# Graph attention followed by a top-2 mixture-of-experts feed-forward layer

A Trainium2 kernel in raw Bass, and a series of changes to it. Each change is traced through the code, then its result is given.

The kernel first runs attention over pairs of 128-row tiles: PE does the projections, scores and context, the Scalar engine evacuates PSUM and takes exponentials, the Vector engine does normalisation statistics, masking and routing, and Pool does small arithmetic and scatters rows by indirect DMA into per-expert regions in DRAM. A second loop handles NB blocks of 256 rows, each with one expert: SP loads the rows and the first layer's weights, PE and the Scalar engine run the two layers, the Vector engine adds the second bias and normalises, and Pool scatters the results back. A last loop weights the two expert outputs of each row by their gates and adds them to the residual. Block buffers rotate two or four deep, except the single `ve3`, and `xgT`, `h1T`, `yb` and `yo` are views of the adjacency buffer `ad`. Each engine has its own instruction stream, and explicit semaphore counts order the streams and also dependent instructions on one engine.

## The inputs

The reference program's inputs, by name, type and shape:

~~~text
x: float32 [128, 64, 256]
adj: float32 [128, 64, 64]
L0_gnn_Wq: float32 [256, 256]
L0_gnn_bq: float32 [256]
L0_gnn_Wk: float32 [256, 256]
L0_gnn_bk: float32 [256]
L0_gnn_Wv: float32 [256, 256]
L0_gnn_bv: float32 [256]
L0_gnn_Wo: float32 [256, 256]
L0_gnn_bo: float32 [256]
L0_ffn_Wg: float32 [256, 8]
L0_ffn_W1: float32 [8, 256, 256]
L0_ffn_b1: float32 [8, 256]
L0_ffn_W2: float32 [8, 256, 256]
L0_ffn_b2: float32 [8, 256]
L0_ffn_gamma: float32 [8, 256]
L0_ffn_beta: float32 [8, 256]
~~~

## The kernel

This version passes the check below. Parts that the changes do not touch are left out, as marked.

~~~python
import concourse.bass as bass
from concourse import mybir
from contextlib import ExitStack
def gnn_moe_kernel(nc, x, adj, Wq, bq, Wk, bk, Wv, bv, Wo, bo, Wg, W1, b1, W2, b2, gamma, beta, out):
    F32 = mybir.dt.float32
    BF16 = mybir.dt.bfloat16
    I32 = mybir.dt.int32
    U32 = mybir.dt.uint32
    ALU = mybir.AluOpType
    ACT = mybir.ActivationFunctionType
    AX = mybir.AxisListType.X
    ds = bass.ds
    P = 128
    B, S, D = x.shape
    E, _, HID = W1.shape
    T = B * S
    TILES = T // P
    PAIRS = TILES // 2
    KC = D // P
    HEADS = 8
    HD = D // HEADS
    HPC = P // HD
    SCALE = float(HD) ** -0.5
    EPS = 1e-5
    TOPK = 2
    BLK = 256
    BH = BLK // P
    CAP = T + BLK
    IDLE = E * CAP
    ROWS = IDLE + BLK
    NB = TOPK * T // BLK + E
    ROW = D + 1
    NOWHERE = TOPK * T
    RB = 4
    ROUTE = 9
    PLACE = 4
    TABLE_STEPS = 15
# ... lines 38 to 40 left out
    rows_dram = nc.dram_tensor("expert_rows", (ROWS, ROW), F32).ap()
    y_dram = nc.dram_tensor("expert_out", (TOPK * T, D), F32).ap()
    y_tiles = y_dram.rearrange("(s t p) d -> p s t d", s=TOPK, p=P)
    ctx = ExitStack()
    with ctx:
        def sb(name, shape, dt=F32):
            return ctx.enter_context(nc.sbuf_tensor(name, shape, dt))
        def sem(name):
            return ctx.enter_context(nc.semaphore(name))
        ident = sb("ident", [P, P])
        before = sb("before", [P, P], BF16)
        ones = sb("ones", [P, P], BF16)
        half_neg = sb("half_neg", [P, 2])
        eps = sb("eps", [P, 2])
        two_pairs = sb("two_pairs", [P, 4], I32)
        expert_no = sb("expert_no", [P, E])
        region = sb("region", [P, E])
        wT = sb("wT", [P, 4, KC, D])
        wg = sb("wg", [P, KC, E])
        bq_c = sb("bq_c", [P, KC])
        bk_c = sb("bk_c", [P, KC])
# ... lines 62 to 114 left out
        ends = sb("ends", [1, E])
        blk_no = sb("blk_no", [1, NB])
        past = sb("past", [1, NB, E])
        past_n = sb("past_n", [1, NB, E])
        exp_f = sb("exp_f", [1, NB])
        skip = sb("skip", [1, NB])
        start_f = sb("start_f", [1, NB])
        start_t = sb("start_t", [1, NB], I32)
        exp_t = sb("exp_t", [1, NB], I32)
        pad = sb("pad", [P, BH, ROW])
        xg = [sb(f"xg{i}", [P, BH, ROW]) for i in range(RB)]
        w1 = [sb(f"w1_{i}", [P, KC, HID]) for i in range(2)]
        xgT, h1T, yb, yo = ([ad[:, (2 * n + i) * 2 * D:(2 * n + i + 1) * 2 * D].rearrange("p (a d) -> p a d", a=2)
                             for i in range(2)] for n in range(4))
        stat3 = [sb(f"stat3_{i}", [P, BH, 6]) for i in range(2)]
        mv3 = [sb(f"mv3_{i}", [P, BH, 2]) for i in range(2)]
        ve3 = sb("ve3", [P, BH])
        rstd3 = [sb(f"rstd3_{i}", [P, BH]) for i in range(2)]
        wn = [w1[0], w1[1]] + [g[:, :, :].rearrange("p a c -> p (a c)")[:, 0:KC * D].rearrange("p (c e) -> p c e", c=KC)
                               for g in xg[0:2]]
        bank = [ctx.enter_context(nc.psum_tensor(f"bank{i}", [P, 512], F32)) for i in range(8)]
        bT, bQ, bK, bV, bS0, bS1, bP0, bP1 = bank
        bS = [bS0, bS1]
        bP = [bP0, bP1]
        LT = 2 * P
        RK = LT + 2 * E
# ... lines 141 to 200 left out
        gates_steps = sem("gates_steps")
        pads_out = sem("pads_out")
        xg_in = [sem(f"xg_in{i}") for i in range(RB)]
        w1_in = [sem(f"w1_in{i}") for i in range(2)]
        xg_turned = sem("xg_turned")
        xgT_ready = sem("xgT_ready")
        h1_done = sem("h1_done")
        h1T_ready = sem("h1T_ready")
        y_done = sem("y_done")
        yb_ready = sem("yb_ready")
        ln3_stats = sem("ln3_stats")
        ln3_var = sem("ln3_var")
        ln3_eps = sem("ln3_eps")
        ln3_rstd = sem("ln3_rstd")
        y_norm = sem("y_norm")
        y_scaled = sem("y_scaled")
        yo_ready = sem("yo_ready")
        y_out = [sem(f"y_out{i}") for i in range(RB)]
        yc_in = [sem(f"yc_in{i}") for i in range(2)]
        added0 = sem("added0")
        added1 = sem("added1")
        out_done = sem("out_done")
        def pairs(eng, body):
            body(0, 0, 0, True, False)
            with eng.Fori(0, (PAIRS - 2) // 2) as i:
                body(i * 2 + 1, i, 1, False, False)
                body(i * 2 + 2, i + 1, 0, False, False)
            body(PAIRS - 1, (PAIRS - 1) // 2, (PAIRS - 1) % 2, False, True)
        def blocks(eng, body):
            for i in range(RB):
                body(i, 0, i)
            with eng.Fori(1, NB // RB - 1) as q:
                for r in range(RB):
                    body(q * RB + r, q, r)
            for i in range(NB - RB, NB):
                body(i, NB // RB - 1, i % RB)
        passed = {}
        def wait_apart(eng, signal, value):
            if eng.engine not in passed:
                passed[eng.engine] = sem(f"passed_{len(passed)}")
            eng.wait_ge(signal, value)
            eng.sem_inc(passed[eng.engine], 1)
        block = ctx.enter_context(nc.Block())
        @block.sync
        def _(sp):
            def load_pair(p, half, par):
                if not (isinstance(p, int) and p < 2):
                    sp.wait_ge(x_in[par], half * 32)
                sp.dma_start(xr[:, ds(p * (2 * D), 2 * D)].rearrange("p (t d) -> p t d", d=D),
                             xt[:, ds(p * 2, 2), :]).then_inc(x_in[par], 16)
                sp.dma_start(ad[:, ds(p * (2 * S), 2 * S)].rearrange("p (t k) -> p t k", k=S),
                             adjt[:, ds(p * 2, 2), :]).then_inc(x_in[par], 16)
            load_pair(0, 0, 0)
            for i, w in enumerate((Wq, Wk, Wv, Wo)):
                sp.dma_start(wn[i][:, :, :], w.rearrange("(c p) e -> p c e", p=P)).then_inc(w_natural, 16)
            load_pair(1, 0, 1)
            def swap_v(p, par):
                sp.wait_ge(v_ready, p + 1)
                for to, at in ((0, S), (S, 0)):
                    sp.dma_start(vs[par][to:to + S, :, :], vn[par][at:at + S, :, :]).then_inc(v_swapped[par], 16)
            swap_v(0, 0)
            load_pair(2, 1, 0)
# ... lines 263 to 269 left out
            swap_v(PAIRS - 1, 1)
            sp.wait_ge(consts_all, 1)
            sp.wait_ge(table, 2)
            sp.wait_ge(rows_out[0], 32 * TOPK * (PAIRS // 2))
            sp.wait_ge(rows_out[1], 32 * TOPK * (PAIRS // 2))
            for e in range(E + 1):
                at = sp.value_load(first_pad[0:1, e:e + 1], min_val=0, max_val=IDLE)
                sp.dma_start(rows_dram[ds(at, BLK), :].rearrange("(a p) c -> p a c", p=P), pad[:, :, :])\
                    .then_inc(pads_out, 16)
            sp.wait_ge(pads_out, 16 * (E + 1))
            sp.wait_ge(table, TABLE_STEPS)
            def load_block(i, q, r):
                at = sp.value_load(start_t[0:1, ds(i, 1)], min_val=0, max_val=IDLE)
                if not (isinstance(i, int) and i < RB):
                    sp.wait_ge(y_out[r], q * (16 * BH))
                sp.dma_start(xg[r][:, :, :], rows_dram[ds(at, BLK), :].rearrange("(a p) c -> p a c", p=P))\
                    .then_inc(xg_in[r], 16)
                ex = sp.value_load(exp_t[0:1, ds(i, 1)], min_val=0, max_val=E - 1)
                if not (isinstance(i, int) and i < 2):
                    sp.wait_ge(h1_done, i - 1)
                sp.dma_start(w1[r % 2][:, :, :], W1.rearrange("e (c p) h -> p (e c) h", p=P)[:, ds(ex * KC, KC), :])\
                    .then_inc(w1_in[r % 2], 16)
            blocks(sp, load_block)
            for r in range(RB):
                sp.wait_ge(y_out[r], 16 * BH * (NB // RB))
            yc = [xgT[0], h1T[0]], [xgT[1], h1T[1]]
            def load_out(p, half, par):
                if not (isinstance(p, int) and p < 2):
                    sp.wait_ge(added1, (p - 1) * 2)
                for s in range(TOPK):
                    sp.dma_start(yc[par][s][:, :, :], y_tiles[:, s, ds(p * 2, 2), :]).then_inc(yc_in[par], 16)
            def store(p):
                sp.wait_ge(added1, p * 2 + 2)
                sp.dma_start(ot[:, ds(p * 2, 2), :],
                             xr[:, ds(p * (2 * D), 2 * D)].rearrange("p (t d) -> p t d", d=D)).then_inc(out_done, 16)
            load_out(0, 0, 0)
            load_out(1, 0, 1)
            with sp.Fori(0, (PAIRS - 2) // 2) as i:
                for k in range(2):
                    store(i * 2 + k)
                    load_out(i * 2 + (2 + k), i + 1, k)
            store(PAIRS - 2)
            store(PAIRS - 1)
            sp.wait_ge(out_done, 16 * PAIRS)
        @block.gpsimd
        def _(pool):
            steps = [0]
            def step(ins):
                steps[0] += 1
                ins.then_inc(pool_steps, 1)
                pool.wait_ge(pool_steps, steps[0])
            step(nc.gpsimd.memset(half_neg[:, :], -0.5))
            step(nc.gpsimd.memset(eps[:, :], EPS))
            step(nc.gpsimd.memset(two_pairs[:, :], 4 * P))
            step(nc.gpsimd.memset(ident[:, :], 0.0))
            nc.gpsimd.affine_select(out=ident[:, :], in_=ident[:, :], compare_op=ALU.not_equal, fill=1.0, base=0,
                                    pattern=[[-1, P]], channel_multiplier=1).then_inc(consts, 1)
            def ln1(p):
                pool.wait_ge(ln1_var, p * 2 + 2)
                nc.gpsimd.tensor_tensor(ve[:, :], mv[:, :, 1], eps[:, :], ALU.add).then_inc(ln1_eps, 1)
                pool.wait_ge(ln1_eps, p + 1)
                nc.gpsimd.tensor_tensor(rstd[:, :], ve[:, :], half_neg[:, :], ALU.pow).then_inc(ln1_rstd, 1)
            ln1(0)
            step(nc.gpsimd.memset(kd[:, :], 0.0))
            step(nc.gpsimd.memset(ones[:, :], 1.0))
            step(nc.gpsimd.memset(before[:, :], 1.0))
            step(nc.gpsimd.affine_select(out=before[:, :], in_=before[:, :], compare_op=ALU.is_gt, fill=0.0, base=0,
                                         pattern=[[1, P]], channel_multiplier=-1))
# ... lines 338 to 342 left out
            for i in range(2):
                nc.gpsimd.iota(rw[i][:, :, :, D:ROW].bitcast(I32), pattern=[[P, 2], [T, TOPK], [0, 1]],
                               base=(i - 2) * 2 * P, channel_multiplier=1).then_inc(dst_ready, 1)
            step(nc.gpsimd.memset(pad[:, :, 0:D], 0.0))
            step(nc.gpsimd.memset(pad[:, :, D:ROW].bitcast(I32), NOWHERE))
            nc.gpsimd.memset(first_pad[:, :], IDLE).then_inc(consts_all, 1)
            ln1(1)
            def ln2(p):
                pool.wait_ge(ln2_var, p * 2 + 2)
                nc.gpsimd.tensor_tensor(ve2[:, :], mv2[:, :, 1], eps[:, :], ALU.add).then_inc(ln2_eps, 1)
                pool.wait_ge(ln2_eps, p + 1)
                nc.gpsimd.tensor_tensor(rstd2[:, :], ve2[:, :], half_neg[:, :], ALU.pow).then_inc(ln2_rstd, 1)
            def scatter(p, half, par):
                pool.wait_ge(pos_ready, p + 1)
                wait_apart(pool, rows_ready, (p + 1) * 4)
                for j in range(2):
                    for s in range(TOPK):
                        nc.gpsimd.indirect_dma_start(rows_dram, bass.IndirectOffsetOnAxis(ap=pos[par][:, j, s:s + 1], axis=0),
                                                     rw[par][:, j, s, :], None).then_inc(rows_out[par], 16)
            def next_dst(p, half, par):
                if isinstance(p, int) and p < 2:
                    pool.wait_ge(dst_ready, 2)
                else:
                    pool.wait_ge(rows_out[par], half * (32 * TOPK))
                v = rw[par][:, :, :, D].bitcast(I32)
                nc.gpsimd.tensor_tensor(v, v, two_pairs[:, :].rearrange("p (j s) -> p j s", j=2), ALU.add)\
                    .then_inc(dst_ready, 1)
            def body(p, half, par, ahead=True):
                pool.wait_ge(h_ready, p * 2 + 2)
                for j in range(2):
                    xj = xr[:, ds(p * (2 * D) + j * D, D)]
                    nc.gpsimd.tensor_tensor(xj, xj, bo_r[:, :], ALU.add).then_inc(xb_ready, 1)
                if not (isinstance(p, int) and p == 0):
                    next_dst(p - 1, half - 1 + par, 1 - par)
                    ln2(p - 1)
                for j in range(2):
                    pool.wait_ge(row_rsum, p * 2 + j + 1)
                    nc.gpsimd.tensor_tensor(pr[j][:, :, :], pr[j][:, :, :],
                                            rsum[:, j, :].unsqueeze(2).broadcast_to([P, HEADS, S]), ALU.mult)\
                        .then_inc(probs_ready, 1)
                if ahead:
                    ln1(p + 2)
                if not (isinstance(p, int) and p < 2):
                    scatter(p - 2, half - 1, par)
            pool.wait_ge(weights_in, 16 * 5)
            body(0, 0, 0)
            body(1, 0, 1)
            with pool.Fori(0, (PAIRS - 4) // 2) as i:
                for k in range(2):
                    body(i * 2 + (2 + k), i + 1, k)
            for p in (PAIRS - 2, PAIRS - 1):
                body(p, p // 2, p % 2, ahead=False)
            scatter(PAIRS - 2, (PAIRS - 2) // 2, 0)
            next_dst(PAIRS - 1, (PAIRS - 1) // 2, 1)
            ln2(PAIRS - 1)
            scatter(PAIRS - 1, (PAIRS - 1) // 2, 1)
            def ln3(i, r):
                if not (isinstance(i, int) and i == 0):
                    pool.wait_ge(ln3_rstd, i)
                pool.wait_ge(ln3_var, i * 2 + 2)
                nc.gpsimd.tensor_tensor(ve3[:, :], mv3[r % 2][:, :, 1], eps[:, 0:BH], ALU.add).then_inc(ln3_eps, 1)
                pool.wait_ge(ln3_eps, i + 1)
                nc.gpsimd.tensor_tensor(rstd3[r % 2][:, :], ve3[:, :], half_neg[:, 0:BH], ALU.pow).then_inc(ln3_rstd, 1)
            def put(i, r):
                wait_apart(pool, yo_ready, i + 1)
                for a in range(BH):
                    nc.gpsimd.indirect_dma_start(
                        y_dram, bass.IndirectOffsetOnAxis(ap=xg[r][:, a, D:ROW].bitcast(U32), axis=0),
                        yo[r % 2][:, a, :], None, bounds_check=NOWHERE - 1, oob_is_err=False).then_inc(y_out[r], 16)
            def blk(i, q, r):
                ln3(i, r)
                if not (isinstance(i, int) and i == 0):
                    put(i - 1, (r - 1) % RB)
            blocks(pool, blk)
            put(NB - 1, (NB - 1) % RB)
        @block.scalar
        def _(act):
# ... lines 420 to 436 left out
            def evac_h(p):
                act.wait_ge(h_turned, p + 1)
                nc.scalar.copy(hT[:, :, :], bT[:, :].rearrange("p (c t) -> p c t", c=KC)).then_inc(hT_ready, 1)
            def evac_q(p):
                act.wait_ge(q_done, p + 1)
                for c in range(KC):
                    nc.scalar.activation(qT[:, c, :], bQ[:, c * 2 * P:(c + 1) * 2 * P], ACT.Identity,
                                         bias=bq_c[:, c:c + 1]).then_inc(qT_ready, 1)
            def evac_k(p):
                act.wait_ge(k_done, p + 1)
                kv = kd[:, :].rearrange("p (c g r k) -> p c g r k", c=KC, g=4, r=HPC)
                for c in range(KC):
                    for r in range(HPC):
                        rows = slice(r * HD, (r + 1) * HD)
                        nc.scalar.activation(kv[rows, c, :, r, :],
                                             bK[rows, c * 2 * P:(c + 1) * 2 * P].rearrange("p (g k) -> p g k", g=4),
                                             ACT.Identity, bias=bk_c[rows, c:c + 1]).then_inc(kd_ready, 1)
            def exps(p, j, first):
                act.wait_ge(shifted, p * 2 + j + 1)
                if not first:
                    act.wait_ge(probs_turned, p * 2 + j - 1)
                nc.scalar.activation(pr[j][:, :, :], sm[j][:, :, :], ACT.Exp).then_inc(exp_done, 1)
            def evac_h2(p):
                act.wait_ge(h2_turned, p + 1)
                nc.scalar.copy(h2T[:, :, :], bT[:, :].rearrange("p (c t) -> p c t", c=KC)).then_inc(h2T_ready, 1)
            def evac_lgT(p):
                act.wait_ge(lgT_done, p + 1)
                nc.scalar.copy(lgT[:, :], bT[0:E, 0:2 * P]).then_inc(lgT_ready, 1)
            def evac_pT(p, j):
                act.wait_ge(probs_turned, p * 2 + j + 1)
                nc.scalar.copy(pT[j][:, :, :], bP[j][:, :].rearrange("p (g q) -> p g q", q=P)).then_inc(pT_ready, 1)
            def evac_c(p, j):
                act.wait_ge(ctx_done, p * 2 + j + 1)
                nc.scalar.copy(cT[j][:, :, :], bP[j][:, 0:KC * P].rearrange("p (c q) -> p c q", c=KC)).then_inc(cT_ready, 1)
# ... lines 471 to 474 left out
            evac_k(0)
            def body(p, half, par, first, last):
                if not last:
                    evac_h(p + 1)
                exps(p, 0, first)
                exps(p, 1, first)
                if not last:
                    evac_q(p + 1)
                    evac_k(p + 1)
                evac_pT(p, 0)
                if not first:
                    evac_h2(p - 1)
                evac_pT(p, 1)
                evac_c(p, 0)
                if not first:
                    evac_lgT(p - 1)
                evac_c(p, 1)
# ... lines 492 to 498 left out
            def evac_x(i, r):
                act.wait_ge(xg_turned, i + 1)
                nc.scalar.copy(xgT[r % 2][:, :, :], bank[r % 2][:, :].rearrange("p (c t) -> p c t", c=KC)).then_inc(xgT_ready, 1)
            def relu(i, r):
                ex = act.value_load(exp_t[0:1, ds(i, 1)], min_val=0, max_val=E - 1)
                act.wait_ge(h1_done, i + 1)
                for c in range(KC):
                    nc.scalar.activation(h1T[r % 2][:, c, :], bank[2 + r % 2][:, c * BLK:(c + 1) * BLK], ACT.Relu,
                                         bias=b1_c[:, ds(ex * KC + c, 1)]).then_inc(h1T_ready, 1)
# ... lines 508 to 510 left out
            def blk(i, q, r):
                if not (isinstance(i, int) and i + 1 >= NB):
                    relu(i + 1, (r + 1) % RB)
                if not (isinstance(i, int) and i + 2 >= NB):
                    evac_x(i + 2, (r + 2) % RB)
            blocks(act, blk)
        @block.vector
        def _(dve):
            def ln_stats(xj, st, mvj, j, stats, var, n):
                nc.vector.bn_stats(st[:, j, :], xj).then_inc(stats, 1)
            def ln1_a(p, half, par):
                wait_apart(dve, x_in[par], half * 32 + 32)
                for j in range(2):
                    nc.vector.bn_stats(stat[:, j, :], xr[:, ds(p * (2 * D) + j * D, D)]).then_inc(ln1_stats, 1)
                for j in range(2):
                    wait_apart(dve, ln1_stats, p * 2 + j + 1)
                    nc.vector.bn_aggr(mv[:, j, :], stat[:, j, :]).then_inc(ln1_var, 1)
            def ln1_b(p):
                if not (isinstance(p, int) and p == 0):
                    dve.wait_ge(h_turned, p)
                dve.wait_ge(ln1_rstd, p + 1)
                for j in range(2):
                    nc.vector.tensor_scalar(hn[:, j, :], xr[:, ds(p * (2 * D) + j * D, D)], mv[:, j, 0:1],
                                            rstd[:, j:j + 1], ALU.subtract, ALU.mult).then_inc(h_ready, 1)
            def evac_v(p, par):
                dve.wait_ge(v_done, p + 1)
                nc.vector.tensor_tensor(vn[par][:, :, :], bV[:, :].rearrange("p (t d) -> p t d", t=2),
                                        bv_r[:, :].unsqueeze(1).broadcast_to([P, 2, D]), ALU.add).then_inc(v_ready, 1)
            def residual(p):
                for j in range(2):
                    dve.wait_ge(o_done, p * 2 + j + 1)
                    if j == 0:
                        dve.wait_ge(xb_ready, p * 2 + 2)
                    xj = xr[:, ds(p * (2 * D) + j * D, D)]
                    nc.vector.tensor_tensor(xj, bP[j][:, KC * P:], xj, ALU.add).then_inc(res_ready, 1)
            def mask_scores(p, j):
                dve.wait_ge(scores_done, p * 2 + j + 1)
                aj = ad[:, ds(p * (2 * S) + j * S, S)]
                nc.vector.scalar_tensor_tensor(out=sm[j][:, :, :], in0=bS[j][:, :].rearrange("p (h k) -> p h k", k=S),
                                               scalar=2.0 * SCALE, in1=aj.unsqueeze(1).broadcast_to([P, HEADS, S]),
                                               op0=ALU.mult, op1=ALU.mult).then_inc(masked, 1)
            def maxima(p, j):
                dve.wait_ge(masked, p * 2 + j + 1)
                nc.vector.reduce_max(mx[:, j, :], sm[j][:, :, :], AX).then_inc(row_max, 1)
            def shift(p, j):
                dve.wait_ge(row_max, p * 2 + j + 1)
                nc.vector.tensor_tensor(sm[j][:, :, :], sm[j][:, :, :],
                                        mx[:, j, :].unsqueeze(2).broadcast_to([P, HEADS, S]), ALU.subtract)\
                    .then_inc(shifted, 1)
            def row_sums(p, j):
                dve.wait_ge(exp_done, p * 2 + j + 1)
                nc.vector.reduce_sum(sums[:, j, :], pr[j][:, :, :], AX).then_inc(row_sum, 1)
            def row_recip(p, j):
                dve.wait_ge(row_sum, p * 2 + j + 1)
                nc.vector.reciprocal(rsum[:, j, :], sums[:, j, :]).then_inc(row_rsum, 1)
            def ln2_a(p):
                for j in range(2):
                    wait_apart(dve, res_ready, p * 2 + j + 1)
                    nc.vector.bn_stats(stat2[:, j, :], xr[:, ds(p * (2 * D) + j * D, D)]).then_inc(ln2_stats, 1)
                for j in range(2):
                    wait_apart(dve, ln2_stats, p * 2 + j + 1)
                    nc.vector.bn_aggr(mv2[:, j, :], stat2[:, j, :]).then_inc(ln2_var, 1)
            def ln2_b(p, par):
                dve.wait_ge(ln2_rstd, p + 1)
                dve.wait_ge(dst_ready, p + 3)
                for j in range(2):
                    for s in range(TOPK):
                        nc.vector.tensor_scalar(rw[par][:, j, s, 0:D], xr[:, ds(p * (2 * D) + j * D, D)],
                                                mv2[:, j, 0:1], rstd2[:, j:j + 1], ALU.subtract, ALU.mult)\
                            .then_inc(rows_ready, 1)
            def choose(p):
                n = [0]
                def did(ins):
                    n[0] += 1
                    ins.then_inc(route, 1)
                def after(k):
                    wait_apart(dve, route, p * ROUTE + k)
                dve.wait_ge(lg_done, p + 1)
                did(nc.vector.tensor_copy(lg[:, :, :], bT[:, LT:LT + 2 * E].rearrange("p (t e) -> p t e", t=2)))
                after(1)
                for j in range(2):
                    did(nc.vector.max(top8[:, j, :], lg[:, j, :]))
                for j in range(2):
# ... lines 594 to 601 left out
                after(8)
                nc.vector.tensor_tensor(cnt[:, :, :], hot[:, :, 0, :], hot[:, :, 1, :], ALU.add).then_inc(cnt_ready, 1)
                dve.wait_ge(cnt_ready, p * 2 + 1)
                did(nc.vector.tensor_tensor(cum[:, 1, :], cum[:, 0, :], cnt[:, 0, :], ALU.add))
                after(ROUTE)
                nc.vector.tensor_tensor(cum[:, 2, :], cum[:, 1, :], cnt[:, 1, :], ALU.add).then_inc(cnt_ready, 1)
                nc.vector.tensor_copy(top[:, ds(p * (2 * TOPK), 2 * TOPK)].rearrange("p (j s) -> p j s", j=2),
                                      top8[:, :, 0:TOPK]).then_inc(top_kept, 1)
                assert n[0] == ROUTE
            def find_place(p, par):
                dve.wait_ge(rank_done, p + 1)
                nc.vector.tensor_tensor(place[:, :, :], bT[:, RK:RK + 2 * E].rearrange("p (t e) -> p t e", t=2),
                                        region[:, :].unsqueeze(1).broadcast_to([P, 2, E]), ALU.add).then_inc(place_steps, 1)
                nc.vector.tensor_copy(cum[:, 0, :], cum[:, 2, :]).then_inc(place_steps, 1)
                dve.wait_ge(place_steps, p * PLACE + 2)
# ... lines 617 to 627 left out
                nc.vector.tensor_copy(pos[par][:, :, :], posf[:, :, :]).then_inc(pos_ready, 1)
            def prepare(p, half, par):
                ln1_a(p, half, par)
                ln1_b(p)
# ... lines 632 to 637 left out
            dve.wait_ge(consts_all, 1)
            def body(p, half, par, first, last, second=False):
                if not (first or second):
                    choose(p - 2)
                if not first:
                    residual(p - 1)
                mask_scores(p, 0)
                mask_scores(p, 1)
                maxima(p, 0)
                maxima(p, 1)
                shift(p, 0)
                shift(p, 1)
                if not first:
                    ln2_a(p - 1)
                row_sums(p, 0)
                row_sums(p, 1)
                row_recip(p, 0)
                row_recip(p, 1)
                if not first:
                    ln2_b(p - 1, 1 - par)
                if not last:
                    evac_v(p + 1, 1 - par)
                if not (first or second):
                    find_place(p - 2, par)
                if not (last or (isinstance(p, int) and p + 2 >= PAIRS)):
                    prepare(p + 2, half + 1, par)
# ... lines 664 to 678 left out
            def tab(ins):
                tabs[0] += 1
                ins.then_inc(table, 1)
                dve.wait_ge(table, tabs[0])
# ... lines 683 to 706 left out
            dve.wait_ge(gate_exp, 1)
            nc.vector.tensor_scalar(gd[:, :], ge[:, :], 1.0, None, ALU.add).then_inc(gates_steps, 1)
            dve.wait_ge(gates_steps, 2)
            nc.vector.reciprocal(gates[:, :, 0], gd[:, :]).then_inc(gates_steps, 1)
            dve.wait_ge(gates_steps, 3)
            nc.vector.tensor_tensor(gates[:, :, 1], ge[:, :], gates[:, :, 0], ALU.mult).then_inc(gates_steps, 1)
            dve.wait_ge(moe_in, 16 * 5)
            def add_b2(i, r):
                ex = dve.value_load(exp_t[0:1, ds(i, 1)], min_val=0, max_val=E - 1)
                if not (isinstance(i, int) and i < 2):
                    dve.wait_ge(yo_ready, i - 1)
                dve.wait_ge(y_done, i + 1)
                nc.vector.tensor_tensor(yb[r % 2][:, :, :], bank[4 + r % 2][:, :].rearrange("p (a d) -> p a d", a=BH),
                                        b2_r[:, ds(ex * D, D)].unsqueeze(1).broadcast_to([P, BH, D]), ALU.add)\
                    .then_inc(yb_ready, 1)
                wait_apart(dve, yb_ready, i + 1)
                for a in range(BH):
                    nc.vector.bn_stats(stat3[r % 2][:, a, :], yb[r % 2][:, a, :]).then_inc(ln3_stats, 1)
                for a in range(BH):
                    wait_apart(dve, ln3_stats, i * BH + a + 1)
                    nc.vector.bn_aggr(mv3[r % 2][:, a, :], stat3[r % 2][:, a, :]).then_inc(ln3_var, 1)
            def finish(i, q, r):
                ex = dve.value_load(exp_t[0:1, ds(i, 1)], min_val=0, max_val=E - 1)
                dve.wait_ge(ln3_rstd, i + 1)
                for a in range(BH):
                    nc.vector.tensor_scalar(yb[r % 2][:, a, :], yb[r % 2][:, a, :], mv3[r % 2][:, a, 0:1],
                                            rstd3[r % 2][:, a:a + 1], ALU.subtract, ALU.mult).then_inc(y_norm, 1)
                dve.wait_ge(y_norm, i * BH + BH)
                nc.vector.tensor_tensor(yb[r % 2][:, :, :], yb[r % 2][:, :, :],
                                        gamma_r[:, ds(ex * D, D)].unsqueeze(1).broadcast_to([P, BH, D]), ALU.mult)\
                    .then_inc(y_scaled, 1)
                dve.wait_ge(y_scaled, i + 1)
                if not (isinstance(i, int) and i < 2):
                    dve.wait_ge(y_out[(r - 2) % RB], (q + r // 2) * (16 * BH))
                nc.vector.tensor_tensor(yo[r % 2][:, :, :], yb[r % 2][:, :, :],
                                        beta_r[:, ds(ex * D, D)].unsqueeze(1).broadcast_to([P, BH, D]), ALU.add)\
                    .then_inc(yo_ready, 1)
            def blk(i, q, r):
                add_b2(i, r)
                if not (isinstance(i, int) and i == 0):
                    finish(i - 1, q if r else q - 1, (r - 1) % RB)
            blocks(dve, blk)
            finish(NB - 1, NB // RB - 1, RB - 1)
            yc = [xgT[0], h1T[0]], [xgT[1], h1T[1]]
            gv = gates[:, :, :].rearrange("p t s -> p (t s)")
            dve.wait_ge(gates_steps, 4)
            def combine(p, half, par, *_):
                dve.wait_ge(yc_in[par], half * 32 + 32)
                for s, done in enumerate((added0, added1)):
                    for j in range(2):
                        if s:
                            dve.wait_ge(added0, p * 2 + j + 1)
                        xj = xr[:, ds(p * (2 * D) + j * D, D)]
                        nc.vector.scalar_tensor_tensor(out=xj, in0=yc[par][s][:, j, :], scalar=gv[:, ds(p * 4 + (2 * j + s), 1)],
                                                       in1=xj, op0=ALU.mult, op1=ALU.add).then_inc(done, 1)
            pairs(dve, combine)
        @block.tensor
        def _(pe):
            mm = nc.tensor.matmul
            pe.wait_ge(consts, 1)
            pe.wait_ge(w_natural, 64)
            for i in range(4):
# ... lines 769 to 773 left out
            def turn_h(p, first):
                pe.wait_ge(h_ready, p * 2 + 2)
                for c in range(KC):
                    for j in range(2):
                        ins = nc.tensor.transpose(bT[:, c * 2 * P + j * P:c * 2 * P + (j + 1) * P],
                                                  hn[:, j, c * P:(c + 1) * P], ident[:, :])
                ins.then_inc(h_turned, 1)
# ... lines 781 to 808 left out
            def turn_h2(p, par):
                pe.wait_ge(rows_ready, p * 4 + 4)
                for c in range(KC):
                    for j in range(2):
                        ins = nc.tensor.transpose(bT[:, c * 2 * P + j * P:c * 2 * P + (j + 1) * P],
                                                  rw[par][:, j, 0, c * P:(c + 1) * P], ident[:, :])
                ins.then_inc(h2_turned, 1)
            def logits(p):
                pe.wait_ge(h2T_ready, p + 1)
                for c in range(KC):
                    ins = mm(bT[0:E, 0:2 * P], wg[:, c, :], h2T[:, c, :], start=(c == 0), stop=(c == KC - 1))
                ins.then_inc(lgT_done, 1)
            def turn_logits(p):
                wait_apart(pe, lgT_ready, p + 1)
                for j in range(2):
                    ins = nc.tensor.transpose(bT[:, LT + j * E:LT + (j + 1) * E], lgT[:, j * P:(j + 1) * P], ident[0:E, 0:E])
                ins.then_inc(lg_done, 1)
            def ranks(p):
                pe.wait_ge(cnt_ready, p * 2 + 2)
                mm(bT[:, RK:RK + 2 * E], before[:, :], cnt[:, :, :], start=True, stop=False)
                mm(bT[:, RK:RK + 2 * E], ones[:, :], cum[:, 0:2, :], start=False, stop=True).then_inc(rank_done, 1)
            def turn_probs(p, j, first):
                pe.wait_ge(probs_ready, p * 2 + j + 1)
                if not first:
                    pe.wait_ge(res_ready, p * 2 + j - 1)
                for g in range(HEADS // 2):
                    ins = nc.tensor.transpose(bP[j][:, g * P:(g + 1) * P], pr[j][:, 2 * g:2 * g + 2, :], ident[:, :])
                ins.then_inc(probs_turned, 1)
            def context(p, j, half, par):
                pe.wait_ge(pT_ready, p * 2 + j + 1)
                pe.wait_ge(v_ready, p + 1)
                wait_apart(pe, v_swapped[par], half * 32 + 32)
                for h in range(HEADS):
                    for b in range(2):
                        s = h % 2
                        v = vn[par] if s == b else vs[par]
                        ins = mm(bP[j][(h % HPC) * HD:(h % HPC + 1) * HD, (h // HPC) * P + b * S:(h // HPC) * P + (b + 1) * S],
                                 v[s * S:(s + 1) * S, j, h * HD:(h + 1) * HD],
                                 pT[j][s * S:(s + 1) * S, h // 2, b * S:(b + 1) * S], start=True, stop=True)
                ins.then_inc(ctx_done, 1)
            def output(p, j):
                pe.wait_ge(cT_ready, p * 2 + j + 1)
                for c in range(KC):
                    ins = mm(bP[j][:, KC * P:], cT[j][:, c, :], wT[:, 3, c, :], start=(c == 0), stop=(c == KC - 1))
                ins.then_inc(o_done, 1)
# ... lines 854 to 856 left out
            project(0, True)
            def body(p, half, par, first, last, second=False):
                scores(p, first)
                if not last:
                    if not (first or second):
                        pe.wait_ge(route, (p - 2) * ROUTE + 1)
                    turn_h(p + 1, False)
                    project(p + 1, False)
                if not (first or second):
                    ranks(p - 2)
                turn_probs(p, 0, first)
                if not first:
                    if not second:
                        pe.wait_ge(place_steps, (p - 2) * PLACE + 1)
                    turn_h2(p - 1, 1 - par)
                turn_probs(p, 1, first)
                context(p, 0, half, par)
                if not first:
                    logits(p - 1)
                context(p, 1, half, par)
                if not first:
                    turn_logits(p - 1)
                output(p, 0)
                output(p, 1)
# ... lines 881 to 897 left out
            def turn_x(i, q, r):
                pe.wait_ge(xg_in[r], q * 16 + 16)
                if not (isinstance(i, int) and i < 2):
                    pe.wait_ge(xgT_ready, i - 1)
                for c in range(KC):
                    for a in range(BH):
                        ins = nc.tensor.transpose(bank[r % 2][:, c * BLK + a * P:c * BLK + (a + 1) * P],
                                                  xg[r][:, a, c * P:(c + 1) * P], ident[:, :])
                ins.then_inc(xg_turned, 1)
            def layer1(i, n, r):
                pe.wait_ge(xgT_ready, i + 1)
                pe.wait_ge(w1_in[r % 2], n * 16 + 16)
                if not (isinstance(i, int) and i < 2):
                    pe.wait_ge(h1T_ready, (i - 1) * KC)
                for f in range(KC):
                    for c in range(KC):
                        ins = mm(bank[2 + r % 2][:, f * BLK:(f + 1) * BLK], w1[r % 2][:, c, f * P:(f + 1) * P],
                                 xgT[r % 2][:, c, :], start=(c == 0), stop=(c == KC - 1))
                ins.then_inc(h1_done, 1)
            def layer2(i, r):
                ex = pe.value_load(exp_t[0:1, ds(i, 1)], min_val=0, max_val=E - 1)
                pe.wait_ge(h1T_ready, i * KC + KC)
                if not (isinstance(i, int) and i < 2):
                    pe.wait_ge(yb_ready, i - 1)
                for a in range(BH):
                    for c in range(KC):
                        ins = mm(bank[4 + r % 2][:, a * D:(a + 1) * D], h1T[r % 2][:, c, a * P:(a + 1) * P],
                                 w2[:, ds(ex * (KC * D) + c * D, D)], start=(c == 0), stop=(c == KC - 1))
                ins.then_inc(y_done, 1)
# ... lines 927 to 929 left out
            def blk(i, q, r):
                if not (isinstance(i, int) and i + 1 >= NB):
                    n = q * 2 + (r + 1) // 2
                    layer1(i + 1, n, (r + 1) % RB)
                if not (isinstance(i, int) and i + 2 >= NB):
                    turn_x(i + 2, q + (r + 2) // RB, (r + 2) % RB)
                layer2(i, r)
            blocks(pe, blk)
_INS = ['x', 'adj', 'L0_gnn_Wq', 'L0_gnn_bq', 'L0_gnn_Wk', 'L0_gnn_bk', 'L0_gnn_Wv', 'L0_gnn_bv', 'L0_gnn_Wo',
        'L0_gnn_bo', 'L0_ffn_Wg', 'L0_ffn_W1', 'L0_ffn_b1', 'L0_ffn_W2', 'L0_ffn_b2', 'L0_ffn_gamma', 'L0_ffn_beta']
def kernel(**inputs):
# ... lines 941 to 946 left out
    for name in _INS:
        a = _np.ascontiguousarray(inputs[name])
        arrays[f"in_{name}_dram"] = a
        args.append(nc.dram_tensor(f"in_{name}_dram", a.shape, _mybir.dt.from_np(a.dtype), kind="ExternalInput").ap())
    out = nc.dram_tensor("out_0_dram", inputs["x"].shape, _mybir.dt.float32, kind="ExternalOutput").ap()
# ... lines 952 to 955 left out
~~~

## The check

Each version is built for the chip and then run in the instruction-level simulator with its race detector on. The run must end, and the outputs must be finite and agree with the reference within bounds. A version can fail by a data race (a PSUM bank conflict among them), a semaphore race, a deadlock, NaN or inf, wrong values, a read of memory that it has not written, or a refusal by the build. The simulator fills memory that was never written with NaN and refuses most reads of bytes that still belong to an earlier tile.

## Change 1, to the kernel above

~~~diff
--- before.py
+++ after.py
@@ -234,12 +234,13 @@
                     body(q * RB + r, q, r)
             for i in range(NB - RB, NB):
                 body(i, NB // RB - 1, i % RB)
-        passed = {}
+        spare = {}
         def wait_apart(eng, signal, value):
-            if eng.engine not in passed:
-                passed[eng.engine] = sem(f"passed_{len(passed)}")
+            if eng.engine not in spare:
+                spare[eng.engine] = eng.alloc_register(f"spare_{len(spare)}")
+                eng.reg_mov(spare[eng.engine], 0)
             eng.wait_ge(signal, value)
-            eng.sem_inc(passed[eng.engine], 1)
+            eng.reg_add(spare[eng.engine], spare[eng.engine], 1)
         block = ctx.enter_context(nc.Block())
         @block.sync
         def _(sp):
~~~

In `wait_apart`, the increment of a per-engine `passed` semaphore after each wait becomes an add on a per-engine `spare` register, which is allocated and zeroed at the engine's first call. Two things are to be checked: whether `reg_mov` sets each `spare` register before any `reg_add` reads it, and whether every instruction after `wait_apart` still starts only once `signal` has reached `value`.

`wait_apart` emits its instructions in program order on one engine. At an engine's first call these are `eng.reg_mov(spare[eng.engine], 0)`, the wait and the `reg_add`; later calls emit the wait and the add. Pool's first call is the `scatter` inside `with pool.Fori(0, (PAIRS - 4) // 2) as i:` at k = 0, because `body` skips `scatter` for p below 2. Its `reg_mov` therefore repeats on every trip: each trip sets 0 and adds 1 twice, and the calls behind the loop add to the last trip's 2. The dictionary is keyed by `eng.engine`, so each register belongs to one sequencer. Every `reg_add` has a `reg_mov` ahead of it, and the repeated zeroing only restarts a tally.

`eng.wait_ge(signal, value)` is unchanged and stands ahead of the add. In `put`, Pool still waits for `yo_ready` of i + 1 before either indirect DMA; in `add_b2`, `bn_stats` still follows the wait for `yb_ready`. The old `sem_inc` came behind the wait and added nothing to its condition, so each following instruction keeps its signal.

Verdict: it passes the check.

Result: the version passed the check.

## Change 2, to the kernel above

~~~diff
--- before.py
+++ after.py
@@ -397,8 +397,6 @@
             ln2(PAIRS - 1)
             scatter(PAIRS - 1, (PAIRS - 1) // 2, 1)
             def ln3(i, r):
-                if not (isinstance(i, int) and i == 0):
-                    pool.wait_ge(ln3_rstd, i)
                 pool.wait_ge(ln3_var, i * 2 + 2)
                 nc.gpsimd.tensor_tensor(ve3[:, :], mv3[r % 2][:, :, 1], eps[:, 0:BH], ALU.add).then_inc(ln3_eps, 1)
                 pool.wait_ge(ln3_eps, i + 1)
@@ -713,8 +711,6 @@
             dve.wait_ge(moe_in, 16 * 5)
             def add_b2(i, r):
                 ex = dve.value_load(exp_t[0:1, ds(i, 1)], min_val=0, max_val=E - 1)
-                if not (isinstance(i, int) and i < 2):
-                    dve.wait_ge(yo_ready, i - 1)
                 dve.wait_ge(y_done, i + 1)
                 nc.vector.tensor_tensor(yb[r % 2][:, :, :], bank[4 + r % 2][:, :].rearrange("p (a d) -> p a d", a=BH),
                                         b2_r[:, ds(ex * D, D)].unsqueeze(1).broadcast_to([P, BH, D]), ALU.add)\
~~~

The change removes Pool's wait on `ln3_rstd` at the head of `ln3` and the Vector engine's wait on `yo_ready` in `add_b2`. Two things are to be checked: whether `ve3` is rewritten only after the previous block's `ALU.pow` has read it, and whether `yb[r % 2]` is rewritten only after `finish` of two blocks earlier has read it.

`ve3` is one buffer for all blocks: `ln3` writes it with an `ALU.add` and reads it with an `ALU.pow` that raises `ln3_rstd`. Pool's `blk` runs `ln3(i, r)` ahead of `put`, and block 0 has no `put`, so block 1's add follows block 0's pow behind only the wait for `ln3_var` of 4. Those four increments come from `add_b2(0)` and `add_b2(1)`, which the Vector engine issues before `finish(0)` waits for `ln3_rstd`. No semaphore puts block 0's read before block 1's write. The Trainium skill's GPSIMD page has each core finish its share before starting the next instruction, so a chip would not be harmed; the race detector requires a semaphore.

`finish(i - 2)` reads `yb[r % 2]` last in the add that raises `yo_ready`, and `add_b2(i)` overwrites it behind `y_done` of i + 1. Up to block NB − 3, PE issues `turn_x(i + 2)` ahead of `layer2(i)`, and that needs `load_block(i + 2)`, which waits for the scatters of block i − 2, so the read is covered. In block NB − 2 no `turn_x` is left, and `add_b2(NB - 2)` has no signal from the read in `finish(NB - 4)`: a second race, met later. The write of `ve3` in block 1 is the first race.

Verdict: it fails with a data race.

Result: the version failed with a data race.

~~~text
RaceCondition: Single-core race (core 0)
WRITE(ve3) without proper synchronization with prior op READ(ve3) which is Pool instruction #442, but this WRITE is only synchronized with Pool instructions through #441.
Prior Instruction I-1105 :  PL TensorTensor wait:S[ln3_eps]>=1 out=[dt.float32@rstd3_0_set:[[2, 128], [1, 2]]] in=[dt.float32@ve3_set:[[2, 128], [1, 2]], dt.float32@half_neg_set:[[2, 128], [1, 2]]] op=AluOpType.pow  update:S[ln3_rstd]++1
Current Instruction I-1107 :  PL TensorTensor wait:S[ln3_var]>=4 out=[dt.float32@ve3_set:[[2, 128], [1, 2]]] in=[dt.float32@mv3_1_set+1:[[4, 128], [2, 2]], dt.float32@eps_set:[[2, 128], [1, 2]]] op=AluOpType.add  update:S[ln3_eps]++1
~~~

## Change 3, to the kernel above

~~~diff
--- before.py
+++ after.py
@@ -52,6 +52,7 @@
         ones = sb("ones", [P, P], BF16)
         half_neg = sb("half_neg", [P, 2])
         eps = sb("eps", [P, 2])
+        no_shift = sb("no_shift", [P, BH], I32)
         two_pairs = sb("two_pairs", [P, 4], I32)
         expert_no = sb("expert_no", [P, E])
         region = sb("region", [P, E])
@@ -122,6 +123,7 @@
         start_t = sb("start_t", [1, NB], I32)
         exp_t = sb("exp_t", [1, NB], I32)
         pad = sb("pad", [P, BH, ROW])
+        dst = [sb(f"dst{i}", [P, BH], U32) for i in range(RB)]
         xg = [sb(f"xg{i}", [P, BH, ROW]) for i in range(RB)]
         w1 = [sb(f"w1_{i}", [P, KC, HID]) for i in range(2)]
         xgT, h1T, yb, yo = ([ad[:, (2 * n + i) * 2 * D:(2 * n + i + 1) * 2 * D].rearrange("p (a d) -> p a d", a=2)
@@ -130,6 +132,7 @@
         mv3 = [sb(f"mv3_{i}", [P, BH, 2]) for i in range(2)]
         ve3 = sb("ve3", [P, BH])
         rstd3 = [sb(f"rstd3_{i}", [P, BH]) for i in range(2)]
+        yc = [(xgT[0], h1T[0]), (xgT[1], h1T[1]), (yb[0], yb[1]), (yo[0], yo[1])]
         wn = [w1[0], w1[1]] + [g[:, :, :].rearrange("p a c -> p (a c)")[:, 0:KC * D].rearrange("p (c e) -> p c e", c=KC)
                                for g in xg[0:2]]
         bank = [ctx.enter_context(nc.psum_tensor(f"bank{i}", [P, 512], F32)) for i in range(8)]
@@ -204,6 +207,7 @@
         w1_in = [sem(f"w1_in{i}") for i in range(2)]
         xg_turned = sem("xg_turned")
         xgT_ready = sem("xgT_ready")
+        dst_kept = sem("dst_kept")
         h1_done = sem("h1_done")
         h1T_ready = sem("h1T_ready")
         y_done = sem("y_done")
@@ -216,7 +220,7 @@
         y_scaled = sem("y_scaled")
         yo_ready = sem("yo_ready")
         y_out = [sem(f"y_out{i}") for i in range(RB)]
-        yc_in = [sem(f"yc_in{i}") for i in range(2)]
+        yc_in = [sem(f"yc_in{i}") for i in range(RB)]
         added0 = sem("added0")
         added1 = sem("added1")
         out_done = sem("out_done")
@@ -281,7 +285,8 @@
             def load_block(i, q, r):
                 at = sp.value_load(start_t[0:1, ds(i, 1)], min_val=0, max_val=IDLE)
                 if not (isinstance(i, int) and i < RB):
-                    sp.wait_ge(y_out[r], q * (16 * BH))
+                    sp.wait_ge(xg_turned, i - (RB - 1))
+                    sp.wait_ge(dst_kept, i - (RB - 1))
                 sp.dma_start(xg[r][:, :, :], rows_dram[ds(at, BLK), :].rearrange("(a p) c -> p a c", p=P))\
                     .then_inc(xg_in[r], 16)
                 ex = sp.value_load(exp_t[0:1, ds(i, 1)], min_val=0, max_val=E - 1)
@@ -292,24 +297,23 @@
             blocks(sp, load_block)
             for r in range(RB):
                 sp.wait_ge(y_out[r], 16 * BH * (NB // RB))
-            yc = [xgT[0], h1T[0]], [xgT[1], h1T[1]]
-            def load_out(p, half, par):
-                if not (isinstance(p, int) and p < 2):
-                    sp.wait_ge(added1, (p - 1) * 2)
+            def load_out(p, q, r):
+                if not (isinstance(p, int) and p < RB):
+                    sp.wait_ge(added1, (p - (RB - 1)) * 2)
                 for s in range(TOPK):
-                    sp.dma_start(yc[par][s][:, :, :], y_tiles[:, s, ds(p * 2, 2), :]).then_inc(yc_in[par], 16)
+                    sp.dma_start(yc[r][s][:, :, :], y_tiles[:, s, ds(p * 2, 2), :]).then_inc(yc_in[r], 16)
             def store(p):
                 sp.wait_ge(added1, p * 2 + 2)
                 sp.dma_start(ot[:, ds(p * 2, 2), :],
                              xr[:, ds(p * (2 * D), 2 * D)].rearrange("p (t d) -> p t d", d=D)).then_inc(out_done, 16)
-            load_out(0, 0, 0)
-            load_out(1, 0, 1)
-            with sp.Fori(0, (PAIRS - 2) // 2) as i:
-                for k in range(2):
-                    store(i * 2 + k)
-                    load_out(i * 2 + (2 + k), i + 1, k)
-            store(PAIRS - 2)
-            store(PAIRS - 1)
+            for r in range(RB):
+                load_out(r, 0, r)
+            with sp.Fori(1, PAIRS // RB) as q:
+                for r in range(RB):
+                    store(q * RB + (r - RB))
+                    load_out(q * RB + r, q, r)
+            for p in range(PAIRS - RB, PAIRS):
+                store(p)
             sp.wait_ge(out_done, 16 * PAIRS)
         @block.gpsimd
         def _(pool):
@@ -407,9 +411,19 @@
                 wait_apart(pool, yo_ready, i + 1)
                 for a in range(BH):
                     nc.gpsimd.indirect_dma_start(
-                        y_dram, bass.IndirectOffsetOnAxis(ap=xg[r][:, a, D:ROW].bitcast(U32), axis=0),
+                        y_dram, bass.IndirectOffsetOnAxis(ap=dst[r][:, a:a + 1], axis=0),
                         yo[r % 2][:, a, :], None, bounds_check=NOWHERE - 1, oob_is_err=False).then_inc(y_out[r], 16)
+            def keep_dst(i, q, r):
+                if not (isinstance(i, int) and i < RB):
+                    pool.wait_ge(y_out[r], q * (16 * BH))
+                pool.wait_ge(xg_in[r], q * 16 + 16)
+                nc.gpsimd.tensor_tensor(dst[r][:, :].bitcast(I32), xg[r][:, :, D].bitcast(I32), no_shift[:, :], ALU.add)\
+                    .then_inc(dst_kept, 1)
+            keep_dst(0, 0, 0)
+            keep_dst(1, 0, 1)
             def blk(i, q, r):
+                if not (isinstance(i, int) and i + 2 >= NB):
+                    keep_dst(i + 2, q + (r + 2) // RB, (r + 2) % RB)
                 ln3(i, r)
                 if not (isinstance(i, int) and i == 0):
                     put(i - 1, (r - 1) % RB)
@@ -747,19 +761,22 @@
                     finish(i - 1, q if r else q - 1, (r - 1) % RB)
             blocks(dve, blk)
             finish(NB - 1, NB // RB - 1, RB - 1)
-            yc = [xgT[0], h1T[0]], [xgT[1], h1T[1]]
             gv = gates[:, :, :].rearrange("p t s -> p (t s)")
             dve.wait_ge(gates_steps, 4)
-            def combine(p, half, par, *_):
-                dve.wait_ge(yc_in[par], half * 32 + 32)
+            def combine(p, q, r):
+                dve.wait_ge(yc_in[r], q * 32 + 32)
                 for s, done in enumerate((added0, added1)):
                     for j in range(2):
                         if s:
                             dve.wait_ge(added0, p * 2 + j + 1)
                         xj = xr[:, ds(p * (2 * D) + j * D, D)]
-                        nc.vector.scalar_tensor_tensor(out=xj, in0=yc[par][s][:, j, :], scalar=gv[:, ds(p * 4 + (2 * j + s), 1)],
+                        nc.vector.scalar_tensor_tensor(out=xj, in0=yc[r][s][:, j, :], scalar=gv[:, ds(p * 4 + (2 * j + s), 1)],
                                                        in1=xj, op0=ALU.mult, op1=ALU.add).then_inc(done, 1)
-            pairs(dve, combine)
+            for r in range(RB):
+                combine(r, 0, r)
+            with dve.Fori(1, PAIRS // RB) as q:
+                for r in range(RB):
+                    combine(q * RB + r, q, r)
         @block.tensor
         def _(pe):
             mm = nc.tensor.matmul
~~~

The change copies each block's row numbers into `dst` by adding `no_shift`, lets `load_block` refill `xg[r]` after `xg_turned` and `dst_kept`, and makes `yc` four buffers deep. Two things are to be checked: whether `xg[r]` is refilled only after `turn_x` and `keep_dst` have read it, and whether `no_shift` holds zeros when `keep_dst` reads it.

`load_block` waits for `xg_turned` and `dst_kept` to reach `i - (RB - 1)`, which is i − 3, before it refills `xg[r]`. `turn_x` raises the first on its last transpose, `keep_dst` raises the second on its add, once per block from block 0. A count of i − 3 covers blocks 0 to i − 4, and block i − 4 is the previous user of `xg[r]` because `RB` is 4. `put` now takes its offsets from `dst[r]`, so the refill comes after both readers.

`no_shift` is a name that this change brings in, on two lines: the allocation `no_shift = sb("no_shift", [P, BH], I32)` and the operand of the `ALU.add` in `keep_dst`. The allocation stores nothing, while its neighbours `eps` and `two_pairs` get their contents from `step(nc.gpsimd.memset(...))`. `keep_dst(0, 0, 0)` starts once `xg_in[0]` reaches 16 and is the first reader. It reads memory that was never written; on a chip, whatever lay there would be added to the row numbers.

Verdict: it reads memory that it has not written, or goes out of bounds.

Result: the version read memory that it had not written, or went out of bounds.

~~~text
RuntimeError: Attempt to read data for sbuf tensor no_shift (id: 11) accessed memory that's uninitialized
~~~

## Change 4, to the kernel above

~~~diff
--- before.py
+++ after.py
@@ -52,6 +52,7 @@
         ones = sb("ones", [P, P], BF16)
         half_neg = sb("half_neg", [P, 2])
         eps = sb("eps", [P, 2])
+        no_shift = sb("no_shift", [P, BH], I32)
         two_pairs = sb("two_pairs", [P, 4], I32)
         expert_no = sb("expert_no", [P, E])
         region = sb("region", [P, E])
@@ -122,6 +123,7 @@
         start_t = sb("start_t", [1, NB], I32)
         exp_t = sb("exp_t", [1, NB], I32)
         pad = sb("pad", [P, BH, ROW])
+        dst = [sb(f"dst{i}", [P, BH], U32) for i in range(RB)]
         xg = [sb(f"xg{i}", [P, BH, ROW]) for i in range(RB)]
         w1 = [sb(f"w1_{i}", [P, KC, HID]) for i in range(2)]
         xgT, h1T, yb, yo = ([ad[:, (2 * n + i) * 2 * D:(2 * n + i + 1) * 2 * D].rearrange("p (a d) -> p a d", a=2)
@@ -204,6 +206,7 @@
         w1_in = [sem(f"w1_in{i}") for i in range(2)]
         xg_turned = sem("xg_turned")
         xgT_ready = sem("xgT_ready")
+        dst_kept = sem("dst_kept")
         h1_done = sem("h1_done")
         h1T_ready = sem("h1T_ready")
         y_done = sem("y_done")
@@ -321,6 +324,7 @@
             step(nc.gpsimd.memset(half_neg[:, :], -0.5))
             step(nc.gpsimd.memset(eps[:, :], EPS))
             step(nc.gpsimd.memset(two_pairs[:, :], 4 * P))
+            step(nc.gpsimd.memset(no_shift[:, :], 0))
             step(nc.gpsimd.memset(ident[:, :], 0.0))
             nc.gpsimd.affine_select(out=ident[:, :], in_=ident[:, :], compare_op=ALU.not_equal, fill=1.0, base=0,
                                     pattern=[[-1, P]], channel_multiplier=1).then_inc(consts, 1)
@@ -407,9 +411,19 @@
                 wait_apart(pool, yo_ready, i + 1)
                 for a in range(BH):
                     nc.gpsimd.indirect_dma_start(
-                        y_dram, bass.IndirectOffsetOnAxis(ap=xg[r][:, a, D:ROW].bitcast(U32), axis=0),
+                        y_dram, bass.IndirectOffsetOnAxis(ap=dst[r][:, a:a + 1], axis=0),
                         yo[r % 2][:, a, :], None, bounds_check=NOWHERE - 1, oob_is_err=False).then_inc(y_out[r], 16)
+            def keep_dst(i, q, r):
+                if not (isinstance(i, int) and i < RB):
+                    pool.wait_ge(y_out[r], q * (16 * BH))
+                pool.wait_ge(xg_in[r], q * 16 + 16)
+                nc.gpsimd.tensor_tensor(dst[r][:, :].bitcast(I32), xg[r][:, :, D].bitcast(I32), no_shift[:, :], ALU.add)\
+                    .then_inc(dst_kept, 1)
+            keep_dst(0, 0, 0)
+            keep_dst(1, 0, 1)
             def blk(i, q, r):
+                if not (isinstance(i, int) and i + 2 >= NB):
+                    keep_dst(i + 2, q + (r + 2) // RB, (r + 2) % RB)
                 ln3(i, r)
                 if not (isinstance(i, int) and i == 0):
                     put(i - 1, (r - 1) % RB)
~~~

The change has Pool copy each block's row numbers from `xg` into `dst` two blocks ahead, and `put` takes its scatter offsets from `dst`. Two things are to be checked: whether the write of `dst[r]` is complete before the indirect DMA in `put` reads it, and whether the waits of `keep_dst` on `y_out` and `xg_in` depend only on scatters that Pool has already issued.

`keep_dst(i)` is issued at the head of `blk(i - 2)`, or before the loop for blocks 0 and 1; `put(i)` follows in `blk(i + 1)`, or after the loop for the last block, behind `wait_apart(pool, yo_ready, i + 1)`. Between them Pool issues block i's `ALU.pow`, which raises `ln3_rstd` to i + 1; `finish(i)` waits for that and raises `yo_ready` to i + 1. The Trainium skill's GPSIMD page has a Q7 core finish its share of one instruction before starting the next, and an instruction complete when all eight cores are done. The pow's increment thus implies that all of `dst[r]` is written before the DMA is issued. `no_shift` is zeroed through `step`, which waits for the memset.

`keep_dst(i)` waits for `y_out[r]` at q * 32: q earlier blocks, two DMAs of 16 each. The newest is block i − 4, whose `put` stands in `blk(i - 3)`. `xg_in[r]` needs `load_block(i)`, held by the same count, and `load_block(i - 1)`, held by `h1_done` of i − 2. Those lead back to scatters of block i − 4 or earlier, so no circle forms.

Verdict: it passes the check.

Result: the version passed the check.

## Change 5, on top of change 1

~~~diff
--- before.py
+++ after.py
@@ -398,8 +398,6 @@
             ln2(PAIRS - 1)
             scatter(PAIRS - 1, (PAIRS - 1) // 2, 1)
             def ln3(i, r):
-                if not (isinstance(i, int) and i == 0):
-                    pool.wait_ge(ln3_rstd, i)
                 pool.wait_ge(ln3_var, i * 2 + 2)
                 nc.gpsimd.tensor_tensor(ve3[:, :], mv3[r % 2][:, :, 1], eps[:, 0:BH], ALU.add).then_inc(ln3_eps, 1)
                 pool.wait_ge(ln3_eps, i + 1)
@@ -836,9 +834,9 @@
                     ins = nc.tensor.transpose(bP[j][:, g * P:(g + 1) * P], pr[j][:, 2 * g:2 * g + 2, :], ident[:, :])
                 ins.then_inc(probs_turned, 1)
             def context(p, j, half, par):
-                pe.wait_ge(pT_ready, p * 2 + j + 1)
+                wait_apart(pe, pT_ready, p * 2 + j + 1)
                 pe.wait_ge(v_ready, p + 1)
-                wait_apart(pe, v_swapped[par], half * 32 + 32)
+                pe.wait_ge(v_swapped[par], half * 32 + 32)
                 for h in range(HEADS):
                     for b in range(2):
                         s = h % 2
~~~

The change removes Pool's wait on `ln3_rstd` in `ln3`, and in `context` it moves `wait_apart` from `v_swapped[par]` to `pT_ready`. Two things are to be checked: whether the matmuls in `context` still start only after `pT_ready`, `v_ready` and `v_swapped[par]` reach their values, and whether `ve3` is rewritten only after the previous block's `ALU.pow` has read it.

`context` issues three waits on PE ahead of its first matmul: `pT_ready` at `p * 2 + j + 1`, `v_ready` at `p + 1` and `v_swapped[par]` at `half * 32 + 32`. The diff keeps each signal, value and position. `wait_apart` contains the same `wait_ge` followed by an add on PE's own `spare` register, so moving it shifts only that add and, at PE's first call, the `reg_mov`. The matmuls still start behind all three signals.

`ve3` has one copy for all blocks. In `ln3(0, 0)` Pool writes it, waits for `ln3_eps` of 1 and issues the `ALU.pow` that reads it and raises `ln3_rstd`. Block 0 has no `put`, so the next Pool instruction to touch data is block 1's `ALU.add` into `ve3`, held only by `ln3_var` of 4. The Vector engine raises that in `add_b2(0)` and `add_b2(1)`, both issued before `finish(0)` waits for `ln3_rstd`; the wait for `yo_ready` in `add_b2` begins at block 2. The count of 4 says nothing of the pow. Per-core order in the Q7 cores would protect a chip, but the check's detector sees an unordered write after a read.

Verdict: it fails with a data race.

Result: the version failed with a data race.

~~~text
RaceCondition: Single-core race (core 0)
WRITE(ve3) without proper synchronization with prior op READ(ve3) which is Pool instruction #442, but this WRITE is only synchronized with Pool instructions through #441.
Prior Instruction I-1106 :  PL TensorTensor wait:S[ln3_eps]>=1 out=[dt.float32@rstd3_0_set:[[2, 128], [1, 2]]] in=[dt.float32@ve3_set:[[2, 128], [1, 2]], dt.float32@half_neg_set:[[2, 128], [1, 2]]] op=AluOpType.pow  update:S[ln3_rstd]++1
Current Instruction I-1108 :  PL TensorTensor wait:S[ln3_var]>=4 out=[dt.float32@ve3_set:[[2, 128], [1, 2]]] in=[dt.float32@mv3_1_set+1:[[4, 128], [2, 2]], dt.float32@eps_set:[[2, 128], [1, 2]]] op=AluOpType.add  update:S[ln3_eps]++1
~~~
